# A change to a kernel

A Trainium2 kernel in raw Bass for eight cores. Each change is traced through the code before it is run; then its result is given, and at the end why.

## The inputs

From the reference program:

~~~python
kernel_name = 'mk_recurrent_d1_jaxref_2048_fd1d37'
def setup_inputs(seed: int = 0):
    np.random.seed(seed)
    _w = jnp.asarray
    def _L0_attn_setup():
        import jax, jax.numpy as jnp
        import numpy as np
        N_EMBD = 2048
        N_Q_HEAD = 16
        N_KV_HEADS = 4
        HEAD_SIZE = N_EMBD // N_Q_HEAD
        GROUP = N_Q_HEAD // N_KV_HEADS
        ROPE_BASE = 10000.0
        def apply_rope(x, seq_offset=0):
            B, H, T, D = x.shape
            half = D // 2
            inv_freq = 1.0 / ROPE_BASE ** (jnp.arange(0, half, dtype=jnp.float32) / half)
            pos = jnp.arange(seq_offset, seq_offset + T, dtype=jnp.float32)
            ang = pos[:, None] * inv_freq[None, :]
            cos = jnp.cos(ang)[None, None].astype(x.dtype)
            sin = jnp.sin(ang)[None, None].astype(x.dtype)
            x1, x2 = (x[..., :half], x[..., half:])
            return jnp.concatenate([x1 * cos - x2 * sin, x2 * cos + x1 * sin], axis=-1)
        key = jax.random.key(seed)
        k0, k1, k2, k3, k4 = jax.random.split(key, 5)
        B, T = (4, 2048)
        s = 1.0 / np.sqrt(N_EMBD)
        x = jax.random.normal(k0, (B, T, N_EMBD), dtype=jnp.float32)
        Wq = jax.random.normal(k1, (N_Q_HEAD * HEAD_SIZE, N_EMBD), dtype=jnp.float32) * s
        Wk = jax.random.normal(k2, (N_KV_HEADS * HEAD_SIZE, N_EMBD), dtype=jnp.float32) * s
        Wv = jax.random.normal(k3, (N_KV_HEADS * HEAD_SIZE, N_EMBD), dtype=jnp.float32) * s
        Wp = jax.random.normal(k4, (N_EMBD, N_Q_HEAD * HEAD_SIZE), dtype=jnp.float32) * s
        return {'x': x, 'Wq': Wq, 'Wk': Wk, 'Wv': Wv, 'Wp': Wp}
    _L0_attn_in = _L0_attn_setup()
    def _L0_ffn_setup():
        import jax, jax.numpy as jnp
        import numpy as np
        ZERO_POINT = 128.0
        def _dequant(wq, scale):
            return (wq.astype(jnp.float32) - ZERO_POINT) * scale[:, None]
        key = jax.random.key(seed)
        ks = jax.random.split(key, 7)
        H, I = (2048, 8192)
        B, S = (2, 2048)
        hidden_state = jax.random.normal(ks[0], (B, S, H), dtype=jnp.float32)
        gate_w = jax.random.randint(ks[1], (I, H), 0, 256, dtype=jnp.int32)
        up_w = jax.random.randint(ks[2], (I, H), 0, 256, dtype=jnp.int32)
        down_w = jax.random.randint(ks[3], (H, I), 0, 256, dtype=jnp.int32)
        gate_scale = jax.random.uniform(ks[4], (I,), dtype=jnp.float32) * 0.02
        up_scale = jax.random.uniform(ks[5], (I,), dtype=jnp.float32) * 0.02
        down_scale = jax.random.uniform(ks[6], (H,), dtype=jnp.float32) * 0.02
        return {'hidden_state': hidden_state, 'gate_w': gate_w, 'gate_scale': gate_scale, 'up_w': up_w, 'up_scale': up_scale, 'down_w': down_w, 'down_scale': down_scale}
    _L0_ffn_in = _L0_ffn_setup()
    _d = {
        "L0_attn_x": _L0_attn_in["x"],
        "L0_attn_Wq": _L0_attn_in["Wq"],
        "L0_attn_Wk": _L0_attn_in["Wk"],
        "L0_attn_Wv": _L0_attn_in["Wv"],
        "L0_attn_Wp": _L0_attn_in["Wp"],
        "L0_ffn_gate_w": _L0_ffn_in["gate_w"],
        "L0_ffn_gate_scale": _L0_ffn_in["gate_scale"],
        "L0_ffn_up_w": _L0_ffn_in["up_w"],
        "L0_ffn_up_scale": _L0_ffn_in["up_scale"],
        "L0_ffn_down_w": _L0_ffn_in["down_w"],
        "L0_ffn_down_scale": _L0_ffn_in["down_scale"],
    }
    _x0 = _d["L0_attn_x"]
    _d["L0_attn_x"] = jax.random.normal(jax.random.fold_in(jax.random.key(seed), 1), (8, 2048, 2048), dtype=_x0.dtype)
    del _x0
    return _d
~~~

## The kernel

This version passes the check below. Parts that the changes do not touch are left out, as marked.

~~~python
import numpy as np
from contextlib import ExitStack
import concourse.bass as bass
import concourse.mybir as mybir
from concourse.bass_utils import run_bass_kernel_spmd
from concourse.alu_op_type import AluOpType as OP
F32 = mybir.dt.float32
BF16 = mybir.dt.bfloat16
I32 = mybir.dt.int32
AF = mybir.ActivationFunctionType
AX = mybir.AxisListType.X
T = 2048
CD = 2048
FI = 8192
NT = 16
NCC = 16
NIC = 64
NU = 256
NP = NU // 2
SC = float(1.0 / np.sqrt(128.0))
KB = 1024
SEM_NAMES = (
    ["cst", "msk", "tab", "a_st", "a_mv", "a_sd", "a_rc", "a_mb", "a_xn", "a_tp", "a_ev",
     "kv_mm", "rp", "v_ev", "q_mm", "wv_ld", "prep", "t_sum", "kt_ld", "v_ld",
     "p1", "p2", "p3", "p4", "p5", "p6", "p7", "w_sub", "w_sum",
     "s1", "s5", "r", "q", "c22", "c12", "c21", "ga", "hh",
     "s_mm", "pv_mm", "mx", "nmin", "ex", "lsum", "rcl", "nrm", "y_ev",
     "h_t", "c_mm", "c_ev", "d_mm", "d_sub", "d_sum",
     "d_y1", "d_xa", "d_x1", "d_z1", "d_y2", "d_x2", "d_z2", "d_y3",
     "e_g", "e_sg", "e_o0", "e_o1"]
    + [f"xld{r}" for r in range(4)] + [f"wk_ld{r}" for r in range(4)]
    + [f"cos_ld{r}" for r in range(4)] + [f"q_st{r}" for r in range(4)]
    + [f"k_st{r}" for r in range(4)] + [f"v_st{r}" for r in range(4)]
    + [f"wq_ld{r}" for r in range(2)] + [f"w_ld{r}" for r in range(2)]
    + [f"qp_ld{r}" for r in range(2)] + [f"y_st{r}" for r in range(2)]
    + [f"yc_ld{r}" for r in range(4)]
    + [f"tr{r}" for r in range(4)] + [f"h_st{r}" for r in range(8)]
    + [f"wp_ld{r}" for r in range(8)] + [f"s_st{r}" for r in range(4)]
    + [f"tb_ld{r}" for r in range(11)] + [f"wd_ld{r}" for r in range(3)]
    + [f"xs_ld{r}" for r in range(6)] + [f"o_st{r}" for r in range(4)]
)
TORD = list(range(16)) * 3 + [7, 15, 14, 13, 12, 11, 10, 9, 8, 6, 5, 4, 3, 2, 1, 0]
def unit(u):
    g, tt, h4 = u // 64, TORD[u // 4], u % 4
    return g, tt, h4, 128 * (tt + 1)
def chunks(u):
    s = unit(u)[3]
    return [(0, s)] if s <= 1024 else [(0, 1024), (1024, s)]
CH0 = [0]
TWO0 = [0]
for _u in range(NU):
    CH0.append(CH0[-1] + len(chunks(_u)))
    TWO0.append(TWO0[-1] + (len(chunks(_u)) == 2))
NS = 128
F16 = mybir.dt.float16
YORD = [3, 2, 1, 0]
CJOBS = ([(cb, jc) for cb in range(4) for jc in YORD[0:2]]
         + [(cb, jc) for jc in YORD[2:4] for cb in range(4)]
         + [(cb, jc) for cq in range(1, 4) for jc in YORD for cb in range(4 * cq, 4 * cq + 4)])
CBANK = [5, 7, 6, 0, 1, 2, 3, 4]
def y_last(jc):
    return max(p for p in range(NP) if unit(2 * p)[1] // 4 == jc)
def step(n):
    return n // 4, n // 2, n % 2, n % 4 >= 2
def early(n):
    return [] if n in (32, 64, 96) else [2 * n]
def late(n):
    return [2 * n, 2 * n + 1] if n in (32, 64, 96) else [2 * n + 1]
def h_place(i):
    return ((0, 0), (1, 1), (0, 1), (1, 0))[i]
ND = 64
HBLK = {"T2": 0, "B11": 1, "T1": 2, "T3": 3, "B21": 4, "B22": 5, "T4": 6}
HSLOT = {"B11": 0, "B22": 1, "B21": 3, "T1": 0, "T3": 2, "T2": 1, "T4": 3}
NTB = 11
def dstep(d):
    return d // 32, (d // 8) % 4, d % 8
PARTS = {d: [] for d in range(ND + 1)}
for _i, _qs in enumerate([[0], [1, 2], [3], [4, 5], [6], [7], [], [], [8, 9], [10], [11, 12],
                          [13, 14], [15]]):
    PARTS[25 + _i] += [(0, _q) for _q in _qs]
for _i, _qs in enumerate([[0, 1], [2, 3], [4, 5], [6], [7, 8], [9, 10], [11, 12],
                          [13, 14, 15]]):
    PARTS[57 + _i] += [(1, _q) for _q in _qs]
def buf(half, q):
    if half == 0:
        return q % 2, q // 2 + 1
    return q % 6, q // 6 + 1 + (8 if q % 6 < 2 else 0)
def build_program():
    nc = bass.Bass("TRN2", target_bir_lowering=False)
    es = ExitStack()
    S = {n: es.enter_context(nc.semaphore(n)) for n in SEM_NAMES}
    def din(name, shape, dt):
        return nc.dram_tensor(name, shape, dt, kind="ExternalInput").ap()
    x_d = din("x", [T, CD], F32)
    xT_d = din("xT", [CD, T], F32)
    wk_d = din("wk", [4, 128, 2048], F32)
    wv_d = din("wv", [128, 8192], F32)
    wq_d = din("wq", [16, 128, 2048], F32)
    wp_d = din("wp", [16, 128, 2048], F32)
    gw_d = din("gw", [32, 128, 4096], I32)
    uw_d = din("uw", [32, 128, 4096], I32)
    dw_d = din("dw", [32, 128, 4096], I32)
    gs_d = din("gs", [128, 64], F32)
    us_d = din("us", [128, 64], F32)
    ds_d = din("ds", [128, 16], F32)
    cos_d = din("cost", [128, T], F32)
    sin_d = din("sint", [128, T], F32)
    idn_d = din("idn", [128, 128], BF16)
    idh_d = din("idh", [128, 128], F16)
    msk_d = din("msk", [128, 128], BF16)
    out_d = nc.dram_tensor("out", [CD, T], F32, kind="ExternalOutput").ap()
    h_scr = nc.dram_tensor("h_scr", [2, 4, 7, 128, 4096], BF16, kind="Internal").ap()
    s_scr = nc.dram_tensor("s_scr", [CD, T], BF16, kind="Internal").ap()
    k_scr = nc.dram_tensor("k_scr", [4, 128, T], BF16, kind="Internal").ap()
    v_scr = nc.dram_tensor("v_scr", [4, 128, NT, 128], BF16, kind="Internal").ap()
    q_scr = nc.dram_tensor("q_scr", [4, 128, NT, 4, 128], BF16, kind="Internal").ap()
    y_scr = nc.dram_tensor("y_scr", [4, 16, 128, 512], BF16, kind="Internal").ap()
    def small(name, cols, dt=F32):
        return es.enter_context(nc.sbuf_tensor(name, [128, cols], dt))
# ... lines 120 to 137 left out
    def at(name, kb, cols, dt):
        with ExitStack() as tmp:
            if kb:
                tmp.enter_context(nc.sbuf_tensor(f"pad_{name}", [128, int(kb * KB)],
                                                 mybir.dt.uint8))
            return tmp.enter_context(nc.sbuf_tensor(name, [128, cols], dt))
    def bank(name, b, n, dt=F32):
        with ExitStack() as tmp:
            if b:
                tmp.enter_context(nc.psum_tensor(f"pad_{name}", [128, 512 * b], F32))
            return tmp.enter_context(
                nc.psum_tensor(name, [128, (512 if dt == F32 else 1024) * n], dt))
    XC = [at(f"XC{c}", 16 * c, 8192, F16) for c in range(4)]
# ... lines 151 to 161 left out
    def halves(c):
        return XC[c][:, 0:4096], XC[c][:, 4096:8192]
    TB = [{f"T{i}": at(f"T{i}_{h}", 64 + 32 * h + 8 * (i - 1), 4096, F16)[:]
           for i in range(1, 5)} for h in range(2)]
# ... lines 166 to 170 left out
    E = [at(f"E{r}", 128 + 4 * r, T, BF16) for r in range(2)]
    PT = at("PT", 136, 16 * 256, BF16)
    ga = [at(f"ga{r}", 144 + 2 * r, 512, F32) for r in range(8)]
    KT = at("KT", 176, T, BF16)
    V = at("V", 180, NT * 128, BF16)
# ... lines 176 to 185 left out
    YC = [at(f"YC{c}", (64, 80, 32, 96)[YORD.index(c)], 8192, BF16) for c in range(4)]
    TR = [at(f"TR{r}", (0, 8, 16, 24, 48, 56, 112, 120, 196, 32, 40)[r], 4096, BF16)
          for r in range(NTB)]
    wd = [at(f"wd{r}", (128, 176, 160)[r], 4096, F16) for r in range(3)]
    wz = [at(f"wz{r}", (136, 168)[r], 4096, F16) for r in range(2)]
    acc = [at(f"acc{r}", 64 + 4 * r if r < 12 else 144 + 4 * (r - 12), 1024, F32)
           for r in range(16)]
    sv = [at(f"sv{r}", (184, 186, 12, 20, 28, 52)[r], 1024, BF16) for r in range(6)]
    xs = [at(f"xs{r}", (188, 192, 8, 16, 24, 48)[r], 1024, F32) for r in range(6)]
    tp = [bank(f"tp{r}", 2 * r, 2, F16) for r in range(2)]
    jb = [bank(f"jb{r}", 4 + r, 1) for r in range(4)]
    sc = [bank(f"sc{r}", 2 * r, 2) for r in range(2)]
    o_ps = bank("o_ps", 4, 1)
    X_ps = bank("X_ps", 5, 1)
    Y_ps = bank("Y_ps", 6, 1)
    Z_ps = bank("Z_ps", 7, 1)
    c_ps = [bank(f"c_ps{r}", r, 1) for r in range(8)]
    DY = [bank(f"DY{r}", (5, 0)[r], 1) for r in range(2)]
    DX = [bank(f"DX{r}", (7, 1)[r], 1) for r in range(2)]
    DZ = [bank(f"DZ{r}", (6, 2)[r], 1) for r in range(2)]
    def xcol(cc, t0, n):
        return XC[t0 // 512][:, cc * 512 + t0 % 512:cc * 512 + t0 % 512 + n]
    def y_col(hd, jc):
        return YC[jc][:, hd * 512:hd * 512 + 512]
    def sync_program(e):
        for tt in range(NT):
            if tt >= 4:
                e.wait_ge(S["a_xn"], tt - 3)
            if tt == 8:
                e.wait_ge(S["wv_ld"], 64)
            e.dma_start(xr[tt % 4][:], x_d[tt * 128:(tt + 1) * 128, :]
                        ).then_inc(S[f"xld{tt % 4}"], 16)
        for q in range(64):
            h, jc = q // 4, q % 4
            e.wait_ge(S["rp"], 4 * (16 + q + 1))
            e.dma_start(q_scr[h // 4, :, 4 * jc:4 * jc + 4, h % 4, :],
                        qst[jc][:].rearrange("p (a t) -> p a t", a=4)
                        ).then_inc(S[f"q_st{jc}"], 16)
            if q == 15:
                for r in range(4):
                    e.wait_ge(S[f"k_st{r}"], 64)
                    e.wait_ge(S[f"v_st{r}"], 64)
                e.wait_ge(S["a_xn"], NT)
                load_kt(e, 0)
                load_v(e, 0)
        load_qp(e, 0)
        for n in range(NS):
            if n % 2 == 0 and n // 2 + 1 < 64:
                load_qp(e, n // 2 + 1)
            if n >= 1:
                if n >= 2 and late(n - 1)[0] != 2 * n - 1:
                    transpose_p(e, 2 * n - 2)
                transpose_p(e, 2 * n - 1)
            if n in (32, 64, 96):
                load_kt(e, n // 32)
            if n >= 2:
                store_y(e, n - 2)
            if n >= 1 and step(n - 1)[3]:
                for blk in ("B11", "B22", "B21"):
                    store_h(e, n - 1, blk)
            if n >= 5 and n % 4 in (1, 2):
                for blk in ("T1", "T3", "T2", "T4"):
                    store_h(e, n - 3, blk)
# ... lines 249 to 266 left out
        for r in range(8):
            e.wait_ge(S[f"h_st{r}"], 16 * (32 if r % 4 == 2 else 64))
        e.wait_ge(S["c_mm"], 16)
        for b in range(9):
# ... lines 271 to 277 left out
    def load_tb(e, b):
        ph = b // 7
        e.dma_start(TR[b % NTB][:], h_scr[ph // 4, ph % 4, b % 7]
                    ).then_inc(S[f"tb_ld{b % NTB}"], 16)
    def load_qp(e, b):
        g, tt = b // 16, TORD[b]
        if b >= 2:
            e.wait_ge(S["s_mm"], CH0[4 * (b - 1)])
        if b == 0:
            for r in range(4):
                e.wait_ge(S[f"q_st{r}"], 16 * 16)
        e.dma_start(qp[b % 2][:].rearrange("p (h t) -> p h t", h=4), q_scr[g, :, tt, :, :]
                    ).then_inc(S[f"qp_ld{b % 2}"], 16)
    def load_kt(e, g):
        if g:
            e.wait_ge(S["s_mm"], CH0[64 * g])
        e.dma_start(KT[:], k_scr[g]).then_inc(S["kt_ld"], 16)
    def load_v(e, g):
        if g:
            e.wait_ge(S["pv_mm"], 32 * g)
        e.dma_start(V[:], v_scr[g].rearrange("p b d -> p (b d)")).then_inc(S["v_ld"], 16)
    def transpose_p(e, u):
        g, tt, h4, s = unit(u)
        p = u // 2
        e.wait_ge(S["nrm"], u + 1)
        if p >= 1:
            e.wait_ge(S["pv_mm"], p)
        e.dma_start_transpose(
            PT[:].rearrange("p (b c) -> p b c", b=16)[
                :, 0:tt + 1, (u % 2) * 128:(u % 2) * 128 + 128],
            E[u % 2][:, 0:s]).then_inc(S[f"tr{u % 4}"], 16)
    def store_y(e, p):
        g, tt, h4, s = unit(2 * p)
        e.wait_ge(S["y_ev"], p + 1)
        e.dma_start(y_scr[tt // 4, 4 * g + h4:4 * g + h4 + 2, :,
                          (tt % 4) * 128:(tt % 4) * 128 + 128].rearrange("h p t -> p h t"),
                    ys[p % 2][:].rearrange("p (h t) -> p h t", h=2)
                    ).then_inc(S[f"y_st{p % 2}"], 16)
    def load_yc(e, jc):
        e.wait_ge(S["y_st0"], 16 * (y_last(jc) // 2 + 1))
        e.wait_ge(S["y_st1"], 16 * (y_last(jc) // 2 + 1))
        e.dma_start(YC[jc][:].rearrange("p (h t) -> p h t", h=16),
                    y_scr[jc].rearrange("h p t -> p h t")
                    ).then_inc(S[f"yc_ld{jc}"], 16)
    def store_h(e, n, blk):
        k2, mt, half, up = step(n)
        b, i = 2 * k2 + half, HSLOT[blk]
        if blk[0] == "B":
            e.wait_ge(S["hh"], 4 * b + i + 1)
        else:
            e.wait_ge(S["h_t"], 4 * b + ("T1", "T3", "T2", "T4").index(blk) + 1)
        kk = k2 % 8
        e.dma_start(h_scr[half, k2 // 8, HBLK[blk], :, kk * 512:kk * 512 + 512],
                    hs[4 * half + i][:]).then_inc(S[f"h_st{4 * half + i}"], 16)
    def gpsimd_program(e):
        for j in range(4):
            t = (1, 2, 3, 3)[j]
            e.wait_ge(S[f"xld{t}"], 16)
            e.dma_start(wk[j][:], wk_d[j]).then_inc(S[f"wk_ld{j}"], 16)
        for j in range(4):
            e.wait_ge(S[f"wk_ld{j}"], 16)
            e.dma_start(wv[:, j * 2048:(j + 1) * 2048], wv_d[:, j * 2048:(j + 1) * 2048]
                        ).then_inc(S["wv_ld"], 16)
        e.wait_ge(S["xld3"], 48)
        load_wq(e, 0)
        load_wq(e, 1)
        for h in range(2, 16):
            load_wq(e, h)
            if h == 9:
                load_w(e, 0)
        for n in range(NS):
            if n % 2 == 0 and n // 2 + 1 < 64:
                if n == 0:
                    e.wait_ge(S["q_mm"], 64)
                    e.wait_ge(S["t_sum"], 8)
                else:
                    e.wait_ge(S["p4"], n)
                load_w(e, n // 2 + 1)
            if n == 126:
                e.wait_ge(S["p4"], 126)
                load_wp(e, 0)
                load_wp(e, 1)
            e.wait_ge(S["s5"], n + 1)
            e.wait_ge(S["q"], n + 1)
            e.tensor_tensor(qq[:], qq[:], s5[:], OP.add).then_inc(S["c22"], 1)
            if n == 127:
                load_wp(e, 2)
        load_wp(e, 3)
        e.wait_ge(S["hh"], 4 * 64)
        e.wait_ge(S["c_mm"], 8)
        for cb in range(4, 8):
            load_wp(e, cb)
        e.wait_ge(S["pv_mm"], NP)
        load_wd(e, 0)
        e.wait_ge(S["c_mm"], 16)
        for cb in range(8, 12):
            load_wp(e, cb)
        load_wd(e, 1)
        e.wait_ge(S["c_mm"], 32)
        for cb in range(12, 16):
            load_wp(e, cb)
        e.wait_ge(S["c_mm"], 48)
        load_wd(e, 2)
        for d in range(ND):
            if 1 <= d and d + 2 < ND:
                e.wait_ge(S["d_mm"], 7 * d)
                load_wd(e, d + 2)
            if d == 24:
                load_xs(e, 0, 0)
                load_xs(e, 0, 1)
            if d == 56:
                for q in range(6):
                    load_xs(e, 1, q)
            if d >= 1:
                for part in PARTS[d - 1]:
                    pool_part(e, *part)
        for part in PARTS[ND - 1] + PARTS[ND]:
            pool_part(e, *part)
        for r in range(4):
            e.wait_ge(S[f"o_st{r}"], 16 * 8)
    def pool_part(e, half, q):
        if on_pool(half, q):
            add_x(e, half, q)
        q += 6 if half else 2
        if q < 16:
            load_xs(e, half, q)
    def load_wd(e, d):
        e.dma_start(wd[d % 3][:], dw_d[d % 32]).then_inc(S[f"wd_ld{d % 3}"], 16)
    def part_done(e, g):
        e.wait_ge(S[f"e_o{g % 2}"], g // 2 + 1)
    def load_xs(e, half, q):
        r = buf(half, q)[0]
        if half == 0 and q >= 2:
            part_done(e, q - 2)
        elif half == 0:
            for i in range(4):
                e.wait_ge(S[f"s_st{i}"], 16 * 16)
        elif q < 6:
            part_done(e, 14)
            part_done(e, 15)
            e.wait_ge(S["d_mm"], 7 * 56)
        else:
            part_done(e, 16 + q - 6)
        e.dma_start(xs[r][:], xT_d[q * 128:(q + 1) * 128, half * 1024:(half + 1) * 1024]
                    ).then_inc(S[f"xs_ld{r}"], 16)
        e.dma_start(sv[r][:], s_scr[q * 128:(q + 1) * 128, half * 1024:(half + 1) * 1024]
                    ).then_inc(S[f"xs_ld{r}"], 16)
    def on_pool(half, q):
        return half == 1 and q % 2 == 1
    def add_x(e, half, q):
        g = 16 * half + q
        e.wait_ge(S["e_sg"], g + 1)
        e.tensor_tensor(acc[q][:], acc[q][:], xs[buf(half, q)[0]][:], OP.add
                        ).then_inc(S[f"e_o{g % 2}"], 1)
    def load_wq(e, h):
        if h >= 2:
            e.wait_ge(S["q_mm"], 4 * (h - 1))
        e.dma_start(wq[h % 2][:], wq_d[h]).then_inc(S[f"wq_ld{h % 2}"], 16)
    def load_wp(e, cb):
        e.dma_start(wp[cb % 8][:], wp_d[cb]).then_inc(S[f"wp_ld{cb % 8}"], 16)
    def load_w(e, mt):
        e.dma_start(raw[mt % 2][:], (uw_d if mt % 2 else gw_d)[mt // 2]
                    ).then_inc(S[f"w_ld{mt % 2}"], 16)
    def t_sum(e, i, dst, x, y):
        if i > 1:
            e.wait_ge(S["t_sum"], i - 1)
        e.tensor_tensor(dst, x, y, OP.subtract).then_inc(S["t_sum"], 1)
    def t_sums(e, i):
        a = TB[i // 5]
        if i % 4 == 1:
            t_sum(e, i, a["T1"], a["B12"], a["B11"])
            t_sum(e, i + 1, a["T2"], a["B22"], a["T1"])
        else:
            t_sum(e, i, a["T3"], a["B22"], a["B12"])
            t_sum(e, i + 1, a["T4"], a["B21"], a["T2"])
    def ln_head(e, tt):
        e.wait_ge(S[f"xld{tt % 4}"], 16 * (tt // 4 + 1))
        if tt >= 2:
            e.wait_ge(S["a_mv"], tt - 1)
        for q in range(4):
            e.bn_stats(st[tt % 2][:, 6 * q:6 * q + 6],
                       xr[tt % 4][:, 512 * q:512 * q + 512]).then_inc(S["a_st"], 1)
        e.wait_ge(S["a_st"], 4 * tt + 4)
        if tt >= 4:
            e.wait_ge(S["a_sd"], tt - 3)
            e.wait_ge(S["a_mb"], tt - 3)
        e.bn_aggr(mv[tt % 4][:], st[tt % 2][:]).then_inc(S["a_mv"], 1)
    def ln_tail(e, tt):
        e.wait_ge(S["a_sd"], tt + 1)
        if tt >= 4:
            e.wait_ge(S["a_xn"], tt - 3)
        e.reciprocal(rc[tt % 4][:], sd[tt % 4][:]).then_inc(S["a_rc"], 1)
        e.wait_ge(S["a_rc"], tt + 1)
        e.scalar_tensor_tensor(mb[tt % 4][:], mv[tt % 4][:, 0:1], -1.0, rc[tt % 4][:],
                               OP.mult, OP.mult).then_inc(S["a_mb"], 1)
    def rope(e, i, ps, jc, dst, scale):
# ... lines 474 to 476 left out
        if i >= 2:
            e.wait_ge(S["rp"], 4 * (i - 1))
        e.scalar_tensor_tensor(a[:], ps[:], scale, cos_b[:, c0:c1], OP.mult, OP.mult
                               ).then_inc(S["rp"], 1)
        e.scalar_tensor_tensor(b[0:64, :], ps[64:128, :], scale, sin_b[64:128, c0:c1],
                               OP.mult, OP.mult).then_inc(S["rp"], 1)
        e.scalar_tensor_tensor(b[64:128, :], ps[0:64, :], scale, sin_b[0:64, c0:c1],
                               OP.mult, OP.mult).then_inc(S["rp"], 1)
        e.wait_ge(S["rp"], 4 * i + 3)
        e.tensor_tensor(dst, a[:], b[:], OP.add).then_inc(S["rp"], 1)
    def w_sub(e, mt):
        e.wait_ge(S[f"w_ld{mt % 2}"], 16 * (mt // 2 + 1))
        e.tensor_scalar(raw[mt % 2][:], raw[mt % 2][:], -128.0, None, OP.add
                        ).then_inc(S["w_sub"], 1)
    def w_sums(e, mt, first):
# ... lines 492 to 495 left out
        if first:
# ... lines 497 to 500 left out
            e.tensor_tensor(z2, z1, a11, OP.subtract).then_inc(S["w_sum"], 1)
        else:
            e.tensor_tensor(z3, a11, a21, OP.subtract).then_inc(S["w_sum"], 1)
            e.wait_ge(S["w_sum"], 4 * mt + 2)
            e.tensor_tensor(z4, a12, z2, OP.subtract).then_inc(S["w_sum"], 1)
    def row_max(e, u):
        ch = chunks(u)
        if u >= 4:
            e.wait_ge(S["ex"], CH0[u - 3])
        for i, (a, b) in enumerate(ch):
            e.wait_ge(S["s_mm"], CH0[u] + i + 1)
            dst = nm[u % 4][:] if len(ch) == 1 else nm2[u % 4][:, i:i + 1]
            e.tensor_reduce(dst, sc[(CH0[u] + i) % 2][:, 0:b - a], AX, OP.max,
                            negate=True).then_inc(S["mx"], 1)
# ... lines 515 to 518 left out
    def normalise(e, u):
        ch, s = chunks(u), unit(u)[3]
        e.wait_ge(S["ex"], CH0[u + 1])
        if len(ch) == 2:
# ... lines 523 to 525 left out
            e.reciprocal(rl[u % 4][:], ls[u % 4][:]).then_inc(S["rcl"], 1)
        else:
            e.reciprocal(rl[u % 4][:], ls2[u % 4][:, 0:1]).then_inc(S["rcl"], 1)
        e.wait_ge(S["rcl"], u + 1)
        e.tensor_scalar(E[u % 2][:, 0:s], E[u % 2][:, 0:s], rl[u % 4][:], None,
                        OP.mult).then_inc(S["nrm"], 1)
    def h_part(e, n, i, src):
        k2, mt, half, up = step(n)
        b, k = 2 * k2 + half, 2 * k2 + h_place(i)[0]
        e.wait_ge(S["ga"], 4 * b + i + 1)
        if k2 >= 1:
            e.wait_ge(S[f"h_st{4 * half + i}"], 16 * k2 * (1 if i == 2 else 2))
        e.scalar_tensor_tensor(hs[4 * half + i][:], src[:], us_c[:, k:k + 1], ga[4 * half + i][:],
                               OP.mult, OP.mult).then_inc(S["hh"], 1)
    def h_diff(e, n, i):
        k2, mt, half, up = step(n)
        b = 2 * k2 + half
        b11, b22, b12, b21 = (hs[4 * half + j] for j in range(4))
        x, y, dst, st = ((b12, b11, b11, 0), (b22, b12, b12, None), (b22, b11, b22, 1),
                         (b21, b22, b21, 3))[i]
        e.wait_ge(S["hh"], 4 * b + 4)
        if i:
            e.wait_ge(S["h_t"], 4 * b + i)
        if st is not None:
            e.wait_ge(S[f"h_st{4 * half + st}"], 16 * (2 * k2 + 1))
        e.tensor_tensor(dst[:], x[:], y[:], OP.subtract).then_inc(S["h_t"], 1)
    def piece_read(e, n, i):
        k2, mt, half, up = step(n)
        e.wait_ge(S["hh" if up else "ga"], 4 * (2 * k2 + half) + i + 1)
    def vector_program(e):
        e.memset(zp_c[:], -128.0).then_inc(S["prep"], 1)
        e.memset(eps_c[:], 1e-5).then_inc(S["prep"], 1)
        for tt in range(5):
            ln_head(e, tt)
            ln_tail(e, tt)
        for c in range(4):
            for hk in range(4):
                tt = 4 * c + 5 + hk
                if tt < NT:
                    ln_head(e, tt)
                e.wait_ge(S["kv_mm"], 8 * c + hk + 1)
                if c >= 1:
                    e.wait_ge(S[f"k_st{hk}"], 16 * c)
# ... lines 569 to 571 left out
        for q in range(64):
            e.wait_ge(S["q_mm"], q + 1)
            if q >= 4:
                e.wait_ge(S[f"q_st{q % 4}"], 16 * (q // 4))
            else:
                e.wait_ge(S[f"k_st{q}"], 64)
            rope(e, 16 + q, jb[q % 4], q % 4, qst[q % 4][:], SC)
# ... lines 579 to 590 left out
        for n in range(NS):
            k2, mt, half, up = step(n)
            more = mt + 1 < 64
            diffs = n >= 4 and n % 4 < 2
            e.wait_ge(S["p6"], n + 1)
            e.wait_ge(S["s1"], n + 1)
# ... lines 597 to 614 left out
            if up:
                e.wait_ge(S["p2"], n + 1)
                h_part(e, n, 0, X_ps)
            if half and more:
                w_sums(e, mt + 1, True)
            for u in early(n):
# ... lines 621 to 635 left out
            if more:
                if half:
                    w_sums(e, mt + 1, False)
                else:
                    w_sub(e, mt + 1)
            if n == NS - 1:
# ... lines 642 to 649 left out
        for i in range(4):
            h_diff(e, NS - 1, i)
        for j, (cb, jc) in enumerate(CJOBS):
            e.wait_ge(S["c_mm"], j + 1)
            if j >= 4:
# ... lines 655 to 659 left out
        for d in range(ND):
            half, ph, rp = dstep(d)
            c1, c2 = acc[2 * rp], acc[2 * rp + 1]
            y, x, z = DY[d % 2], DX[d % 2], DZ[d % 2]
            if ph:
                e.wait_ge(S["d_mm"], 7 * d + 1)
                e.wait_ge(S["d_z2"], d - 7)
                e.wait_ge(S["d_y1"], d)
                e.tensor_tensor(c1[:, 512:1024], y[:], c1[:, 512:1024], OP.add
                                ).then_inc(S["d_y1"], 1)
            e.wait_ge(S["d_mm"], 7 * d + 2)
            e.wait_ge(S["d_y1"], d + 1)
            if ph == 0:
                e.wait_ge(S["d_x1"], d + 1)
            e.tensor_tensor(c1[:, 512:1024], x[:], c1[:, 512:1024], OP.add
                            ).then_inc(S["d_xa"], 1)
            if ph:
                e.wait_ge(S["d_y2"], d - 7)
                e.wait_ge(S["d_x1"], d)
                e.wait_ge(S["d_y3"], d - 7)
                e.tensor_tensor(c2[:].rearrange("p (b t) -> p b t", b=2),
                                x[:, None, :].to_broadcast([128, 2, 512]),
                                c2[:].rearrange("p (b t) -> p b t", b=2), OP.add
                                ).then_inc(S["d_x1"], 1)
            e.wait_ge(S["d_mm"], 7 * d + 3)
            e.wait_ge(S["d_x1"], d + 1)
            e.tensor_tensor(c2[:, 512:1024], z[:], c2[:, 512:1024], OP.add
                            ).then_inc(S["d_z1"], 1)
            e.wait_ge(S["d_mm"], 7 * d + 4)
            e.wait_ge(S["d_z1"], d + 1)
            e.tensor_tensor(c2[:, 512:1024], y[:], c2[:, 512:1024], OP.add
                            ).then_inc(S["d_y2"], 1)
            if d + 1 < ND:
                d_sums(e, d + 1, True)
            if ph:
                e.wait_ge(S["d_mm"], 7 * d + 5)
                e.wait_ge(S["d_x2"], d)
                e.tensor_tensor(c1[:, 0:512], x[:], c1[:, 0:512], OP.add
                                ).then_inc(S["d_x2"], 1)
            if d + 1 < ND:
                d_sums(e, d + 1, False)
            e.wait_ge(S["d_mm"], 7 * d + 6)
            e.wait_ge(S["d_xa"], d + 1)
            e.tensor_tensor(c1[:, 512:1024], z[:], c1[:, 512:1024], OP.add
                            ).then_inc(S["d_z2"], 1)
            e.wait_ge(S["d_mm"], 7 * d + 7)
            e.wait_ge(S["d_x1"], d + 1)
            e.tensor_tensor(c2[:, 0:512], y[:], c2[:, 0:512], OP.add
                            ).then_inc(S["d_y3"], 1)
            for part in PARTS[d]:
                combine(e, *part)
        for part in PARTS[ND]:
            combine(e, *part)
    def d_sums(e, d, first):
        w, z = wd[d % 3], wz[d % 2]
        a11, a12, a21, a22 = (w[:, i * 1024:i * 1024 + 1024] for i in range(4))
        z1, z2, z3, z4 = (z[:, i * 1024:i * 1024 + 1024] for i in range(4))
        e.wait_ge(S["d_sub"], d + 1)
        if first:
            if d >= 2:
                e.wait_ge(S["d_mm"], 7 * (d - 2) + 6)
            elif d == 1:
                e.wait_ge(S["c_mm"], 64)
            e.tensor_tensor(z1, a21, a22, OP.add).then_inc(S["d_sum"], 1)
            e.wait_ge(S["d_sum"], 4 * d + 1)
            e.tensor_tensor(z2, z1, a11, OP.subtract).then_inc(S["d_sum"], 1)
        else:
            e.tensor_tensor(z3, a11, a21, OP.subtract).then_inc(S["d_sum"], 1)
            e.wait_ge(S["d_sum"], 4 * d + 2)
            e.tensor_tensor(z4, a12, z2, OP.subtract).then_inc(S["d_sum"], 1)
    def combine(e, half, q):
        g = 16 * half + q
        e.wait_ge(S["e_g"], g + 1)
        r, n = buf(half, q)
        e.wait_ge(S[f"xs_ld{r}"], 32 * n)
        e.tensor_tensor(acc[q][:], acc[q][:], sv[r][:], OP.mult
                        ).then_inc(S["e_sg"], 1)
        if not on_pool(half, q):
            add_x(e, half, q)
    def ln_sqrt(e, tt):
        e.wait_ge(S["a_mv"], tt + 1)
        if tt >= 4:
            e.wait_ge(S["a_rc"], tt - 3)
        e.activation(sd[tt % 4][:], mv[tt % 4][:, 1:2], AF.Sqrt, bias=eps_c[:], scale=1.0
                     ).then_inc(S["a_sd"], 1)
    def ln_apply(e, tt):
        e.wait_ge(S["a_mb"], tt + 1)
        if tt >= 2:
            e.wait_ge(S["a_tp"], tt - 1)
        e.activation(xnb[tt % 2][:], xr[tt % 4][:], AF.Identity, bias=mb[tt % 4][:],
                     scale=rc[tt % 4][:]).then_inc(S["a_xn"], 1)
    def xnT_evict(e, tt):
        e.wait_ge(S["a_tp"], tt + 1)
        e.activation(XC[tt // 4][:].rearrange("p (c t) -> p c t", c=NCC)[
                         :, :, (tt % 4) * 128:(tt % 4 + 1) * 128],
                     tp[tt % 2][:].rearrange("p (c t) -> p c t", c=NCC),
                     AF.Identity).then_inc(S["a_ev"], 1)
    def v_evict(e, tt):
        c, i = tt // 4, tt % 4
        e.wait_ge(S["kv_mm"], 8 * c + 4 + i + 1)
        if c >= 1:
            e.wait_ge(S[f"v_st{i}"], 16 * c)
        e.activation(vst[i][:], jb[i][:], AF.Identity).then_inc(S["v_ev"], 1)
    def kv_store(e, c, i):
        e.wait_ge(S["rp"], 4 * (4 * c + i + 1))
        e.dma_start(k_scr[i, :, c * 512:c * 512 + 512], qst[i][:]
                    ).then_inc(S[f"k_st{i}"], 16)
        e.wait_ge(S["v_ev"], 4 * c + i + 1)
        e.dma_start(v_scr[:, :, 4 * c + i, :].rearrange("g p d -> p g d"),
                    vst[i][:].rearrange("p (g d) -> p g d", g=4)
                    ).then_inc(S[f"v_st{i}"], 16)
    def cos_load(e, c):
        e.dma_start(cos_b[:, c * 512:c * 512 + 512], cos_d[:, c * 512:c * 512 + 512]
                    ).then_inc(S[f"cos_ld{c}"], 16)
        e.dma_start(sin_b[:, c * 512:c * 512 + 512], sin_d[:, c * 512:c * 512 + 512]
                    ).then_inc(S[f"cos_ld{c}"], 16)
    def y_evict(e, p):
        e.wait_ge(S["pv_mm"], p + 1)
        if p >= 2:
            e.wait_ge(S[f"y_st{p % 2}"], 16 * (p // 2))
        e.activation(ys[p % 2][:], o_ps[:, 0:256], AF.Identity).then_inc(S["y_ev"], 1)
    def exps(e, u):
# ... lines 782 to 786 left out
        if len(ch) == 1:
            e.wait_ge(S["mx"], CH0[u + 1])
        else:
            e.wait_ge(S["nmin"], TWO0[u + 1])
        for i, (a, b) in enumerate(ch):
            e.activation(E[u % 2][:, a:b], sc[(CH0[u] + i) % 2][:, 0:b - a], AF.Exp,
                         bias=nm[u % 4][:], accum_out=ls2[u % 4][:, i:i + 1]
                         ).then_inc(S["ex"], 1)
    def gate_part(e, n, i, src):
        k2, mt, half, up = step(n)
        if k2 >= 1:
            e.wait_ge(S["hh"], 4 * (2 * (k2 - 1) + half) + i + 1)
        k = 2 * k2 + h_place(i)[0]
        e.activation(ga[4 * half + i][:], src[:], AF.Silu, scale=gs_c[:, k:k + 1]
                     ).then_inc(S["ga"], 1)
    def scalar_program(e):
# ... lines 803 to 808 left out
        e.dma_start(msk[:], msk_d).then_inc(S["msk"], 16)
        e.wait_ge(S["prep"], 2)
        for tt in range(4):
            ln_sqrt(e, tt)
# ... lines 813 to 846 left out
        for n in range(NS):
# ... lines 848 to 865 left out
            for u in early(n):
                exps(e, u)
            if not up:
                e.wait_ge(S["p2"], n + 1)
                gate_part(e, n, 0, X_ps)
# ... lines 871 to 874 left out
            if n >= 1:
                y_evict(e, n - 1)
            if not up:
                e.wait_ge(S["c21"], n + 1)
                gate_part(e, n, 3, s1[n % 2])
        exps(e, 2 * NS - 1)
        y_evict(e, NP - 1)
        for j, (cb, jc) in enumerate(CJOBS):
            e.wait_ge(S["c_ev"], j + 1)
            e.dma_start(s_scr[cb * 128:(cb + 1) * 128, jc * 512:(jc + 1) * 512],
                        sst[j % 4][:]).then_inc(S[f"s_st{j % 4}"], 16)
            if j == 48:
                sub_d(e, 0)
        for d in range(ND):
            half, ph, rp = dstep(d)
            c1, c2 = acc[2 * rp], acc[2 * rp + 1]
            y, x = DY[d % 2], DX[d % 2]
            if ph == 0:
                e.wait_ge(S["d_mm"], 7 * d + 1)
                if half:
                    e.wait_ge(S[f"o_st{2 * rp % 4}"], 16 * (2 * rp // 4 + 1))
                e.activation(c1[:, 512:1024], y[:], AF.Identity).then_inc(S["d_y1"], 1)
                e.wait_ge(S["d_mm"], 7 * d + 2)
                if half:
                    e.wait_ge(S[f"o_st{(2 * rp + 1) % 4}"], 16 * ((2 * rp + 1) // 4 + 1))
                e.activation(c2[:].rearrange("p (b t) -> p b t", b=2),
                             x[:, None, :].to_broadcast([128, 2, 512]), AF.Identity
                             ).then_inc(S["d_x1"], 1)
            if d >= 1 and dstep(d - 1)[1] == 3:
                silus(e, d - 1)
            if d + 1 < ND:
                sub_d(e, d + 1)
            if ph == 0:
                e.wait_ge(S["d_mm"], 7 * d + 5)
                e.activation(c1[:, 0:512], x[:], AF.Identity).then_inc(S["d_x2"], 1)
            if d >= 1:
                for part in PARTS[d - 1]:
                    out_store(e, *part)
        silus(e, ND - 1)
        for part in PARTS[ND - 1] + PARTS[ND]:
            out_store(e, *part)
    def sub_d(e, d):
        e.wait_ge(S[f"wd_ld{d % 3}"], 16 * (d // 3 + 1))
        e.activation(wd[d % 3][:], wd[d % 3][:], AF.Identity, bias=zp_c[:], scale=1.0
                     ).then_inc(S["d_sub"], 1)
    def silus(e, d):
        half, ph, rp = dstep(d)
        for i, done in ((0, ("d_x2", "d_z2")), (1, ("d_y2", "d_y3"))):
            q = 2 * rp + i
            for sem in done:
                e.wait_ge(S[sem], d + 1)
            e.activation(acc[q][:], acc[q][:], AF.Silu, scale=ds_c[:, q:q + 1]
                         ).then_inc(S["e_g"], 1)
    def out_store(e, half, q):
        g = 16 * half + q
        part_done(e, g)
        if g >= 4:
            e.wait_ge(S[f"o_st{g % 4}"], 16 * (g // 4))
        e.dma_start(out_d[q * 128:(q + 1) * 128, half * 1024:(half + 1) * 1024], acc[q][:]
                    ).then_inc(S[f"o_st{g % 4}"], 16)
    def x_transposes(e, tt):
        e.wait_ge(S["a_xn"], tt + 1)
        if tt >= 2:
            e.wait_ge(S["a_ev"], tt - 1)
        for cc in range(NCC):
            i = e.transpose(tp[tt % 2][:, cc * 128:(cc + 1) * 128],
                            xnb[tt % 2][:, cc * 128:(cc + 1) * 128], idh[:])
        i.then_inc(S["a_tp"], 1)
    def rows_job(e, dst, w, jc, done):
        for cc in range(NCC):
            i = e.matmul(dst[:], w[:, cc * 128:(cc + 1) * 128], xcol(cc, jc * 512, 512),
                         start=(cc == 0), stop=(cc == NCC - 1))
        i.then_inc(done, 1)
    def k_job(e, c, hk):
        if hk == 0:
            e.wait_ge(S["a_ev"], 4 * c + 4)
        if c == 0:
            e.wait_ge(S[f"wk_ld{hk}"], 16)
        else:
            e.wait_ge(S["v_ev"], 4 * (c - 1) + hk + 1)
        rows_job(e, jb[hk], wk[hk], c, S["kv_mm"])
    def v_job(e, c, i):
        tt = 4 * c + i
        if tt == 0:
            e.wait_ge(S["wv_ld"], 64)
        e.wait_ge(S["rp"], 4 * tt + 3)
        for cc in range(NCC):
            m = e.matmul(jb[i][:], xcol(cc, tt * 128, 128), wv[:, cc * 512:(cc + 1) * 512],
                         start=(cc == 0), stop=(cc == NCC - 1))
        m.then_inc(S["kv_mm"], 1)
    def product(e, ps, w, blk, x, first, done):
        for cc in range(8):
            i = e.matmul(ps[:], w[:, blk * 1024 + cc * 128:blk * 1024 + cc * 128 + 128],
                         x[:, cc * 512:cc * 512 + 512],
                         start=(first and cc == 0), stop=(cc == 7), skip_group_check=True)
        i.then_inc(done, 1)
    def scores(e, u):
        g, tt, h4, s = unit(u)
        if u % 64 == 0:
            e.wait_ge(S["kt_ld"], 16 * (g + 1))
        if u % 4 == 0:
            e.wait_ge(S[f"qp_ld{(u // 4) % 2}"], 16 * (u // 8 + 1))
        q = qp[(u // 4) % 2][:, h4 * 128:h4 * 128 + 128]
        for i, (a, b) in enumerate(chunks(u)):
            n = CH0[u] + i
            if n >= 2:
                e.wait_ge(S["ex"], n - 1)
            for c0 in range(a, b, 512):
                c1 = min(c0 + 512, b)
                m = e.matmul(sc[n % 2][:, c0 - a:c1 - a], q,
                             KT[:, c0:c1], start=True, stop=(c1 < s))
            if b == s:
                m = e.matmul(sc[n % 2][:, s - 128 - a:s - a], idn[:], msk[:],
                             start=False, stop=True)
            m.then_inc(S["s_mm"], 1)
    def pv(e, p):
        g, tt, h4, s = unit(2 * p)
        if p % 32 == 0:
            e.wait_ge(S["v_ld"], 16 * (g + 1))
        for r in (0, 1):
            u = 2 * p + r
# ... lines 996 to 1003 left out
    def proj_job(e, j):
# ... lines 1005 to 1016 left out
        elif j <= 6:
            e.wait_ge(S["ex"], CH0[NU])
        else:
            e.wait_ge(S["y_ev"], NP)
        for hd in range(NCC):
# ... lines 1022 to 1024 left out
    def down_product(e, d, ps, w, blk, h, first):
        tb = 7 * (d // 8) + HBLK[h]
        if d % 8 == 0:
            e.wait_ge(S[f"tb_ld{tb % NTB}"], 16 * (tb // NTB + 1))
        for kk in range(8):
            i = e.matmul(ps[:], w[:, blk * 1024 + kk * 128:blk * 1024 + kk * 128 + 128],
                         TR[tb % NTB][:, kk * 512:kk * 512 + 512],
                         start=(first and kk == 0), stop=(kk == 7), skip_group_check=True)
        i.then_inc(S["d_mm"], 1)
    def bank_free(e, d, sem, b):
        if d >= 2:
            e.wait_ge(S[sem], d - 1)
        else:
            e.wait_ge(S["c_ev"], 57 + 3 * d + b)
    def tensor_program(e):
        e.wait_ge(S["cst"], 16)
        for tt in range(4):
            x_transposes(e, tt)
        for c in range(4):
            for hk in range(4):
                k_job(e, c, hk)
                if c < 3 and hk in (0, 2):
                    x_transposes(e, 4 * c + 4 + hk // 2)
            for i in range(4):
                v_job(e, c, i)
                if c < 3 and i in (0, 2):
                    x_transposes(e, 4 * c + 6 + i // 2)
        for q in range(64):
# ... lines 1053 to 1055 left out
            if q < 4:
                e.wait_ge(S["v_ev"], 12 + q + 1)
            else:
                e.wait_ge(S["rp"], 4 * (16 + q - 4) + 3)
            rows_job(e, jb[q % 4], wq[h % 2], jc, S["q_mm"])
        e.wait_ge(S["rp"], 4 * 80)
        e.wait_ge(S["msk"], 32)
        for n in range(NS):
            k2, mt, half, up = step(n)
            w, z, x = raw[mt % 2], ws[mt % 2], TB[half]
            if n == 0:
                e.wait_ge(S["t_sum"], 8)
            e.wait_ge(S["w_sub"], mt + 1)
            if n >= 1:
# ... lines 1070 to 1092 left out
        for j in range(64):
            if j == 3:
                pv(e, NP - 1)
            proj_job(e, j)
        for d in range(ND):
            w, z = wd[d % 3], wz[d % 2]
            y, x, zp = DY[d % 2], DX[d % 2], DZ[d % 2]
# ... lines 1100 to 1119 left out
        def _(e):
            sync_program(e)
        @block.gpsimd
        def _(e):
            gpsimd_program(e)
        @block.vector
        def _(e):
            vector_program(e)
        @block.scalar
        def _(e):
            scalar_program(e)
        @block.tensor
        def _(e):
            tensor_program(e)
    es.close()
    return nc
def _consts():
    import ml_dtypes
# ... lines 1138 to 1144 left out
    msk = np.where(jj > ii, -1e30, 0.0).astype(ml_dtypes.bfloat16)
    return (np.ascontiguousarray(cos.astype(np.float32)),
            np.ascontiguousarray(sin.astype(np.float32)),
            np.ascontiguousarray(idn), np.ascontiguousarray(idh), np.ascontiguousarray(msk))
def _slabs(w, rows, dt):
    w = np.asarray(w, dt)
    o, i = w.shape
    w = w.reshape(o // rows, rows, i // 128, 128).transpose(0, 3, 2, 1)
    return np.ascontiguousarray(w).reshape(o // rows, 128, (i // 128) * rows)
def _pairs(w):
    w = np.asarray(w, np.int32).reshape(32, 2, 128, 2, 8, 128).transpose(0, 5, 1, 3, 4, 2)
    return np.ascontiguousarray(w).reshape(32, 128, 4096)
def _down(w):
    w = np.asarray(w, np.int32).reshape(8, 2, 128, 4, 8, 2, 128)
    return np.ascontiguousarray(w.transpose(3, 0, 6, 1, 5, 4, 2)).reshape(32, 128, 4096)
_NC_CACHE = [None]
def kernel(L0_attn_x, L0_attn_Wq, L0_attn_Wk, L0_attn_Wv, L0_attn_Wp,
# ... lines 1162 to 1186 left out
    res = run_bass_kernel_spmd(nc, in_maps, core_ids=list(range(8)))
    return np.stack([np.ascontiguousarray(np.asarray(res.results[b]["out"]).T)
                     for b in range(8)], axis=0)
if __name__ == "__main__":
# ... lines 1191 to 1193 left out
~~~

## The check

Each version is built for the chip and then run in the instruction-level simulator with its race detector on. The run must end, and the outputs must be finite and agree with the reference within bounds. A version can fail by a data race, a semaphore race, a deadlock, NaN or inf, wrong values, a read of memory that it has not written, or a refusal by the build. The simulator fills memory that was never written with NaN and refuses most reads of bytes that still belong to an earlier tile.

## Change 1, to the kernel above

~~~diff
--- before.py
+++ after.py
@@ -21,7 +21,7 @@
 KB = 1024
 SEM_NAMES = (
     ["cst", "msk", "tab", "a_st", "a_mv", "a_sd", "a_rc", "a_mb", "a_xn", "a_tp", "a_ev",
-     "kv_mm", "rp", "v_ev", "q_mm", "wv_ld", "prep", "t_sum", "kt_ld", "v_ld",
+     "kv_mm", "rp", "v_ev", "q_mm", "prep", "t_sum", "kt_ld", "v_ld",
      "p1", "p2", "p3", "p4", "p5", "p6", "p7", "w_sub", "w_sum",
      "s1", "s5", "r", "q", "c22", "c12", "c21", "ga", "hh",
      "s_mm", "pv_mm", "mx", "nmin", "ex", "lsum", "rcl", "nrm", "y_ev",
@@ -29,6 +29,7 @@
      "d_y1", "d_xa", "d_x1", "d_z1", "d_y2", "d_x2", "d_z2", "d_y3",
      "e_g", "e_sg", "e_o0", "e_o1"]
     + [f"xld{r}" for r in range(4)] + [f"wk_ld{r}" for r in range(4)]
+    + [f"wv_ld{r}" for r in range(4)]
     + [f"cos_ld{r}" for r in range(4)] + [f"q_st{r}" for r in range(4)]
     + [f"k_st{r}" for r in range(4)] + [f"v_st{r}" for r in range(4)]
     + [f"wq_ld{r}" for r in range(2)] + [f"w_ld{r}" for r in range(2)]
@@ -78,7 +79,7 @@
 for _i, _qs in enumerate([[0], [1, 2], [3], [4, 5], [6], [7], [], [], [8, 9], [10], [11, 12],
                           [13, 14], [15]]):
     PARTS[25 + _i] += [(0, _q) for _q in _qs]
-for _i, _qs in enumerate([[0, 1], [2, 3], [4, 5], [6], [7, 8], [9, 10], [11, 12],
+for _i, _qs in enumerate([[0], [1, 2], [3], [4, 5], [6, 7], [8, 9], [10, 11, 12],
                           [13, 14, 15]]):
     PARTS[57 + _i] += [(1, _q) for _q in _qs]
 def buf(half, q):
@@ -211,8 +212,8 @@
         for tt in range(NT):
             if tt >= 4:
                 e.wait_ge(S["a_xn"], tt - 3)
-            if tt == 8:
-                e.wait_ge(S["wv_ld"], 64)
+            if 4 <= tt < 8:
+                e.wait_ge(S[f"wv_ld{tt - 4}"], 16)
             e.dma_start(xr[tt % 4][:], x_d[tt * 128:(tt + 1) * 128, :]
                         ).then_inc(S[f"xld{tt % 4}"], 16)
         for q in range(64):
@@ -337,7 +338,7 @@
         for j in range(4):
             e.wait_ge(S[f"wk_ld{j}"], 16)
             e.dma_start(wv[:, j * 2048:(j + 1) * 2048], wv_d[:, j * 2048:(j + 1) * 2048]
-                        ).then_inc(S["wv_ld"], 16)
+                        ).then_inc(S[f"wv_ld{j}"], 16)
         e.wait_ge(S["xld3"], 48)
         load_wq(e, 0)
         load_wq(e, 1)
@@ -396,8 +397,6 @@
         for r in range(4):
             e.wait_ge(S[f"o_st{r}"], 16 * 8)
     def pool_part(e, half, q):
-        if on_pool(half, q):
-            add_x(e, half, q)
         q += 6 if half else 2
         if q < 16:
             load_xs(e, half, q)
@@ -422,8 +421,6 @@
                     ).then_inc(S[f"xs_ld{r}"], 16)
         e.dma_start(sv[r][:], s_scr[q * 128:(q + 1) * 128, half * 1024:(half + 1) * 1024]
                     ).then_inc(S[f"xs_ld{r}"], 16)
-    def on_pool(half, q):
-        return half == 1 and q % 2 == 1
     def add_x(e, half, q):
         g = 16 * half + q
         e.wait_ge(S["e_sg"], g + 1)
@@ -691,6 +688,9 @@
                             ).then_inc(S["d_y2"], 1)
             if d + 1 < ND:
                 d_sums(e, d + 1, True)
+            else:
+                for part in PARTS[d]:
+                    combine(e, *part)
             if ph:
                 e.wait_ge(S["d_mm"], 7 * d + 5)
                 e.wait_ge(S["d_x2"], d)
@@ -706,8 +706,9 @@
             e.wait_ge(S["d_x1"], d + 1)
             e.tensor_tensor(c2[:, 0:512], y[:], c2[:, 0:512], OP.add
                             ).then_inc(S["d_y3"], 1)
-            for part in PARTS[d]:
-                combine(e, *part)
+            if d + 1 < ND:
+                for part in PARTS[d]:
+                    combine(e, *part)
         for part in PARTS[ND]:
             combine(e, *part)
     def d_sums(e, d, first):
@@ -734,8 +735,7 @@
         e.wait_ge(S[f"xs_ld{r}"], 32 * n)
         e.tensor_tensor(acc[q][:], acc[q][:], sv[r][:], OP.mult
                         ).then_inc(S["e_sg"], 1)
-        if not on_pool(half, q):
-            add_x(e, half, q)
+        add_x(e, half, q)
     def ln_sqrt(e, tt):
         e.wait_ge(S["a_mv"], tt + 1)
         if tt >= 4:
@@ -910,8 +910,10 @@
             if d >= 1:
                 for part in PARTS[d - 1]:
                     out_store(e, *part)
+        for part in PARTS[ND - 1]:
+            out_store(e, *part)
         silus(e, ND - 1)
-        for part in PARTS[ND - 1] + PARTS[ND]:
+        for part in PARTS[ND]:
             out_store(e, *part)
     def sub_d(e, d):
         e.wait_ge(S[f"wd_ld{d % 3}"], 16 * (d // 3 + 1))
@@ -956,7 +958,8 @@
     def v_job(e, c, i):
         tt = 4 * c + i
         if tt == 0:
-            e.wait_ge(S["wv_ld"], 64)
+            for r in range(4):
+                e.wait_ge(S[f"wv_ld{r}"], 16)
         e.wait_ge(S["rp"], 4 * tt + 3)
         for cc in range(NCC):
             m = e.matmul(jb[i][:], xcol(cc, tt * 128, 128), wv[:, cc * 512:(cc + 1) * 512],
~~~

### Trace

1. The hunks, in order.
   - Semaphore names: `wv_ld` goes and `wv_ld0..3` come in.
   - `PARTS` for half 1: the sixteen parts at keys 57 to 64 are regrouped.
   - `sync_program`: the wait `wv_ld >= 64` at tt = 8 becomes `wv_ld{tt-4} >= 16` at tt = 4..7.
   - `gpsimd_program`: wv load j increments `wv_ld{j}`.
   - `pool_part` loses its `add_x`, `on_pool` is deleted, and `combine` always calls `add_x`. The add's buffers are acc and xs; its semaphores are e_sg, e_o0 and e_o1.
   - `vector_program`: at d = 63 the `PARTS[63]` combines move from the end of the step to just after `d_y2`.
   - `scalar_program`: `out_store` of `PARTS[63]` moves ahead of `silus(63)`.
   - `v_job`: tt = 0 waits on four semaphores.

2. Do the semaphores still fit? The first list holds 11+9+9+9+9+6+8+4 = 65 names and the ranged lists 24+8+4+12+12+14+10 = 84, so 149 in all. After the change there are 149 - 1 + 4 = 152. The Trainium skill's overview gives 256 per NeuronCore, of which some are reserved, so there is likely room. Every printed use of `S["wv_ld"]` was edited. The left-out lines of sync, scalar and tensor could hold another, but none is visible.

3. Can the new sync waits deadlock? At tt = 4, sync waits `a_xn >= 1` and then `wv_ld0 >= 16`. The gpsimd queue issues wk loads after `xld1`, `xld2` and `xld3` reach 16, which come from tt = 1..3, issued with no wait. Each wv load j then waits only `wk_ld{j} >= 16`. Nothing on that path needs an xr load with tt >= 4. The later `xld3 >= 48` needs tt = 3, 7 and 11, and it stands after all four wv loads. No cycle arises.

4. Did the removed tt = 8 wait order anything else? `load_wq` follows `xld3 >= 48`, so the tt = 11 load has landed. Sync issued that load after tt = 4, 5, 6 and 7, each of which waited for one wv load in full. The old order, with all of wv landed before tt = 8, still holds through the waits at tt = 4..7.

5. Who orders the TensorE reads of wv? `v_job` at tt = 0 runs `for r in range(4): e.wait_ge(S[f"wv_ld{r}"], 16)` ahead of its matmuls. Each semaphore gets one DMA of 16, so the value 16 means all of that column block. The four blocks of 2048 columns cover all 8192. Later v_jobs sit behind on the same queue.

6. Is `PARTS` complete and in order? The new list gives 57:[0], 58:[1,2], 59:[3], 60:[4,5], 61:[6,7], 62:[8,9], 63:[10,11,12], 64:[13,14,15]. All of 0 to 15 occur once, ascending. The counts `g + 1` in e_sg and `g // 2 + 1` in e_o need that order, and it is kept.

7. Does each combine find its SiLU issued? Scalar runs `silus(e, d - 1)` in iteration d, so iteration 57 gives q = 0,1, iteration 58 gives up to 3, and iteration 63 gives up to 13.
   - Step 57, q = 0: `e_g >= 17`, given by `silus(56)`, which needs vector steps through 56 only.
   - Step 60, q = 5: available through iteration 59.
   - Step 63, q = 12: `e_g >= 29`, given by `silus(62)` in scalar iteration 63, which waits `d_x2`, `d_z2`, `d_y2`, `d_y3 >= 63`, all made by the end of step 62.

   The mid-step position at d = 63 therefore asks for nothing made later in step 63.

8. Does the scalar queue reach `silus(62)` without help from step 63? Iteration 62 ends with `out_store` of 6 and 7, done by vector at the end of step 61. Iteration 63 starts with `silus(62)`, and there is no `sub_d`. After it comes `out_store` of 8 and 9, combined at the end of step 62. The path is open.

9. Does the new scalar tail block? `out_store` of 10, 11, 12 waits `e_o0 >= 14`, `e_o1 >= 14`, `e_o0 >= 15` (g = 26, 27, 28). Vector reaches these inside step 63 without `silus(63)`. Scalar then runs `silus(63)`, waiting `d_z2` and `d_y3 >= 64`, which vector makes after the combines. Vector's `PARTS[64]` then waits up to `e_g >= 32`. The order is consistent on both queues.

10. Do the xs and sv loads arrive in time? Gpsimd iteration 56 loads q = 0..5. `pool_part` for q then waits part q and loads q + 6.
    - Iteration 58: part 0, load 6; needed at step 61.
    - Iteration 61: `load_wd(63)` waits `d_mm >= 427`, then parts 4 and 5 bring 10 and 11; needed at step 63.
    - Iteration 62: parts 6 and 7 bring 12 and 13.
    - Iteration 63: parts 8 and 9 bring 14 and 15.

    Each load waits on a part finished at an earlier step than the one that uses it. Gpsimd iterations run on `d_mm`, which moves with TensorE and the vector bank reads of earlier steps.

11. Can TensorE be starved by the combines inside step 63? The combines wait on e_g, xs_ld and e_sg only, and steps 7 and 10 show those come without later d_mm. TensorE's lines in that step are left out, but the combines do not wait on them.

12. Is slot reuse still ordered with gpsimd no longer adding? `load_xs(1, q)` for q >= 6 runs `part_done(e, 16 + q - 6)`. Its e_o increment sits on the `add_x` that reads xs, and that add waits `e_sg`, set by the multiply that reads sv. Both reads are covered. For q = 7, slot 1, the wait is `e_o1 >= 9`; eight odd parts of half 0 plus part 17 give exactly 9, all from vector.

13. Is the add legal and ordered on VectorE? It takes two fp32 [128, 1024] SBUF tensors, both starting at partition 0. The Trainium skill's VectorE page warns that program order on the engine does not make a read-after-write safe. Here `e.wait_ge(S["e_sg"], g + 1)` stands between the multiply and the add on acc[q].

14. Do the moved combines touch step 63's accumulators? That step writes acc[14] and acc[15], while the combines touch acc[10], acc[11] and acc[12]. `out_store` reads acc[q] after its e_o count.

15. Weighing: no fault was found. The riskiest new access is the mid-step combine of q = 12 at d = 63, reading acc[12] and xs slot 0. It is closed by `e.wait_ge(S["e_g"], g + 1)` and `e.wait_ge(S[f"xs_ld{r}"], 32 * n)`, both satisfied from earlier steps. The residual doubt is a `wv_ld` use in unprinted lines. The forecast is a pass.

Verdict before the run: it passes the check (chance of passing: 94 in 100).

### Result

The version passed the check.

## Why change 1 passed

A near version failed with a semaphore race:

~~~text
SemaphoreRace: SP (I-51) waits for semaphore $115 wv_ld >= 16, which can be met by Pool (I-2406) (incremented it to 16) and also by Pool (I-2412) (incremented it to 64): on hardware the wait may pass after either.
~~~

From that version to this one (the hunks that bear on the fault; 4 others are left out):

~~~diff
--- before.py
+++ after.py
@@ -22,5 +22,5 @@
 SEM_NAMES = (
     ["cst", "msk", "tab", "a_st", "a_mv", "a_sd", "a_rc", "a_mb", "a_xn", "a_tp", "a_ev",
-     "kv_mm", "rp", "v_ev", "q_mm", "wv_ld", "prep", "t_sum", "kt_ld", "v_ld",
+     "kv_mm", "rp", "v_ev", "q_mm", "prep", "t_sum", "kt_ld", "v_ld",
      "p1", "p2", "p3", "p4", "p5", "p6", "p7", "w_sub", "w_sum",
      "s1", "s5", "r", "q", "c22", "c12", "c21", "ga", "hh",
@@ -30,4 +30,5 @@
      "e_g", "e_sg", "e_o0", "e_o1"]
     + [f"xld{r}" for r in range(4)] + [f"wk_ld{r}" for r in range(4)]
+    + [f"wv_ld{r}" for r in range(4)]
     + [f"cos_ld{r}" for r in range(4)] + [f"q_st{r}" for r in range(4)]
     + [f"k_st{r}" for r in range(4)] + [f"v_st{r}" for r in range(4)]
@@ -213,5 +214,5 @@
                 e.wait_ge(S["a_xn"], tt - 3)
             if 4 <= tt < 8:
-                e.wait_ge(S["wv_ld"], 16 * (tt - 3))
+                e.wait_ge(S[f"wv_ld{tt - 4}"], 16)
             e.dma_start(xr[tt % 4][:], x_d[tt * 128:(tt + 1) * 128, :]
                         ).then_inc(S[f"xld{tt % 4}"], 16)
@@ -338,5 +339,5 @@
             e.wait_ge(S[f"wk_ld{j}"], 16)
             e.dma_start(wv[:, j * 2048:(j + 1) * 2048], wv_d[:, j * 2048:(j + 1) * 2048]
-                        ).then_inc(S["wv_ld"], 16)
+                        ).then_inc(S[f"wv_ld{j}"], 16)
         e.wait_ge(S["xld3"], 48)
         load_wq(e, 0)
@@ -963,5 +959,6 @@
         tt = 4 * c + i
         if tt == 0:
-            e.wait_ge(S["wv_ld"], 64)
+            for r in range(4):
+                e.wait_ge(S[f"wv_ld{r}"], 16)
         e.wait_ge(S["rp"], 4 * tt + 3)
         for cc in range(NCC):
~~~

The weak place is the split of one late wait into four early ones. The passing kernel before the change had four loads adding 16 each to `wv_ld`, but its printed waits were for 64, the total: all four loads must finish, so no other set of increments can meet it.

The near version kept the shared semaphore and put intermediate waits on it: `e.wait_ge(S["wv_ld"], 16 * (tt - 3))`. Before each wv load the Pool queue waits only on `wk_ld{j}`, so no wait orders one wv load's increments against another's. The message says the SP wait for 16 can be met by Pool I-2406 (to 16) or I-2412 (to 64), likely the first and last wv loads.

The deciding rule is in the message, and the Trainium skill's DMA page agrees: with two DMAs in flight on one semaphore, an intermediate count does not tell which has landed.

This version closes that with `.then_inc(S[f"wv_ld{j}"], 16)`, waited as `e.wait_ge(S[f"wv_ld{tt - 4}"], 16)`: one load, one semaphore, full count. `v_job` waits for all four, replacing 64. The moved combines hold by their `e_g` and `xs_ld` waits. Chip behaviour was not run.

The trace in hindsight. The forecast was right. Step 5 decided it: "Each semaphore gets one DMA of 16", so 16 names one column block. The trace never said what a shared semaphore would have cost, which is what the near version shows.

Step 10 is false in one clause: "Gpsimd iterations run on `d_mm`". At 62 and 63 `d + 2 < ND` fails, so those wait only on parts; its load table recounts correctly.

The counts recompute: 65 + 84 = 149, then 152; `e_o1 >= 9` for q = 7; `e_g >= 29` for q = 12; `d_mm >= 427`. Step 11 leaned partly on TensorE lines left out. The pass settles, for the simulator, the doubts on a stray `wv_ld` use and on step 63.

To carry over. When a wait for the total on a semaphore shared by several unordered DMAs is split into earlier waits and the loads stay unordered, check that each load, or each group of loads waited for as a total, has its own semaphore, and that every consumer of the whole now waits on all of them or is ordered behind such waits.
